# A change to a kernel

A Trainium2 kernel in raw Bass. Each change is traced through the code before it is run; then its result is given, and at the end why.

## The inputs

From the reference program:

~~~python
kernel_name = 'mk_xattn_ffn_d1_seqx_r2_f4ff48'
~~~

The reference program's inputs, by name, type and shape:

~~~text
x: float32 [2, 1024, 512]
ctx_768: float32 [2, 2048, 384]
L0_xattn_ln1_g: float32 [512]
L0_xattn_ln1_b: float32 [512]
L0_xattn_ln2_g: float32 [384]
L0_xattn_ln2_b: float32 [384]
L0_xattn_Wq: float32 [512, 512]
L0_xattn_bq: float32 [512]
L0_xattn_Wk: float32 [384, 512]
L0_xattn_bk: float32 [512]
L0_xattn_Wv: float32 [384, 512]
L0_xattn_bv: float32 [512]
L0_xattn_Wo: float32 [512, 512]
L0_xattn_bo: float32 [512]
L0_ffn_q_node_w: float32 [15, 512]
L0_ffn_q_node_b: float32 [15]
L0_ffn_q_w1: float32 [16, 512, 64]
L0_ffn_q_b1: float32 [16, 64]
L0_ffn_q_w2: float32 [16, 64, 512]
L0_ffn_q_b2: float32 [16, 512]
L0_ffn_k_node_w: float32 [15, 512]
L0_ffn_k_node_b: float32 [15]
L0_ffn_k_w1: float32 [16, 512, 64]
L0_ffn_k_b1: float32 [16, 64]
L0_ffn_k_w2: float32 [16, 64, 512]
L0_ffn_k_b2: float32 [16, 512]
L0_ffn_v_node_w: float32 [15, 512]
L0_ffn_v_node_b: float32 [15]
L0_ffn_v_w1: float32 [16, 512, 64]
L0_ffn_v_b1: float32 [16, 64]
L0_ffn_v_w2: float32 [16, 64, 512]
L0_ffn_v_b2: float32 [16, 512]
~~~

## The kernel

This version passes the check below. Parts that the changes do not touch are left out, as marked.

~~~python
from contextlib import ExitStack
import numpy as np
import concourse.bass as bass
from concourse import mybir
F32 = mybir.dt.float32
F32R = mybir.dt.float32r
F16 = mybir.dt.float16
I32 = mybir.dt.int32
ALU = mybir.AluOpType
ACT = mybir.ActivationFunctionType
AX = mybir.AxisListType
ds = bass.ds
P = 128
BANK = 512
EPS = 1e-5
def build(nc, x, ctx, ln1_g, ln1_b, ln2_g, ln2_b, Wq, bq, Wk, bk, Wv, bv, Wo, bo, trees, out):
    B, SQ, D = x.shape
    SC, DC = ctx.shape[1:]
    E = Wq.shape[1]
    KD, KC, KE = D // P, DC // P, E // P
    TQ, TC = SQ // P, SC // P
    NT = B * TQ
    NODES, _ = trees[0]["node_w"].shape
# ... lines 24 to 29 left out
    XQ_TILES = BANK // P
    HALVES = SQ // BANK
    SBANKS = SC // BANK
    KBANKS = SQ // BANK
    x_rows = x.rearrange("b s d -> (b s) d")
    out_rows = out.rearrange("b s d -> (b s) d")
    ctx_rows = ctx.rearrange("b s d -> (b s) d")
    mid_rows = nc.dram_tensor("mid_rows", [B * SQ, D], F32, kind="Internal").ap()
    norm_rows = nc.dram_tensor("norm_rows", [B * SQ, D], F32, kind="Internal").ap()
# ... lines 39 to 41 left out
    def sb(name, shape, dt=F32):
        return scope.enter_context(nc.sbuf_tensor(name, shape, dt))
    def sem(name):
        return top.enter_context(nc.semaphore(name))
    with top:
        pS = top.enter_context(nc.psum_tensor("pS", [P, 4 * BANK], F32))
        pT = [top.enter_context(nc.psum_tensor(f"pT{i}", [P, BANK], F32)) for i in range(2)]
        pZ = top.enter_context(nc.psum_tensor("pZ", [P, BANK], F32))
        pE = top.enter_context(nc.psum_tensor("pE", [P, BANK], F32))
        def bank(i):
            return pS[:, i * BANK:(i + 1) * BANK]
        ident = sb("ident", [P, P])
# ... lines 54 to 56 left out
        ctxT_lo = sb("ctxT_lo", [P, KC, SC], F32R)
        ctx_hi = sb("ctx_hi", [P, TC, DC], F32R)
        ctx_lo = sb("ctx_lo", [P, TC, DC], F32R)
        M_hi = sb("M_hi", [P, KD, DC], F32R)
        M_lo = sb("M_lo", [P, KD, DC], F32R)
        N_hi = sb("N_hi", [P, KC, D], F32R)
        N_lo = sb("N_lo", [P, KC, D], F32R)
        vectors = ((ln1_g, KD), (ln1_b, KD), (ln2_g, KC), (ln2_b, KC), (bq, KE), (bv, KE))
        NV = sum(k for _, k in vectors)
        columns = sb("columns", [P, NV])
        g1c, b1c, g2c, b2c, bqc, bvc = (
            columns[:, sum(k for _, k in vectors[:i]):sum(k for _, k in vectors[:i + 1])] for i in range(len(vectors)))
        u_col = sb("u_col", [P, KC])
# ... lines 70 to 85 stand in the diff
        wv_raw = sb("wv_raw", [P, KC, E])
        wo_raw = sb("wo_raw", [P, KE, D])
        wqT = sb("wqT", [P, KE, D])
        wkT = sb("wkT", [P, KE, DC])
        wvT = sb("wvT", [P, KE, DC])
        M_full = sb("M_full", [P, KD, DC])
        M_gain = sb("M_gain", [P, KD, DC])
        bvB = sb("bvB", [P, KE, P])
        vector_rows = sb("vector_rows", [NV, P])
# ... lines 95 to 101 stand in the diff
        PT_lo = sb("PT_lo", [P, TC * P], F32R)
        probs = sb("probs", [P, SC])
# ... lines 104 to 108 left out
        zT = sb("zT", [P, DC])
        zT_hi = sb("zT_hi", [P, DC], F32R)
        zT_lo = sb("zT_lo", [P, DC], F32R)
        x_res = sb("x_res", [P, D])
        x_resb = sb("x_resb", [P, D])
        x_mid = sb("x_mid", [P, D])
        x_norm = sb("x_norm", [P, D])
# ... lines 116 to 152 left out
        FT = F * NT
# ... lines 154 to 157 left out
        before = sb("before", [P, P], F16)
# ... lines 159 to 167 left out
        part = sb("part", [P, 2 * FT])
# ... lines 169 to 226 left out
        M_ready = sem("M_ready")
        N_filled = sem("N_filled")
        N_hi_ready = sem("N_hi_ready")
        N_ready = sem("N_ready")
        bvB_ready = sem("bvB_ready")
        bias_filled = sem("bias_filled")
# ... lines 233 to 239 stand in the diff
        half_ready = sem("half_ready")
        c_normed = sem("c_normed")
        c_hi_ready = sem("c_hi_ready")
        c_lo_ready = sem("c_lo_ready")
# ... lines 244 to 251 stand in the diff
        xT_hi_ready = sem("xT_hi_ready")
        xT_lo_ready = sem("xT_lo_ready")
        q_filled = sem("q_filled")
        q_full_ready = sem("q_full_ready")
        q_hi_ready = sem("q_hi_ready")
        q_ready = sem("q_ready")
        scored = sem("scored")
# ... lines 259 to 264 left out
        z_filled = sem("z_filled")
# ... lines 266 to 269 left out
        zT_hi_ready = sem("zT_hi_ready")
        zT_lo_ready = sem("zT_lo_ready")
        res_in = sem("res_in")
        res_ready = sem("res_ready")
        o_filled = sem("o_filled")
        mid_ready = sem("mid_ready")
        mid_norm_step = sem("mid_norm_step")
        mid_normed = sem("mid_normed")
        mid_stored = sem("mid_stored")
        norm_stored = sem("norm_stored")
# ... lines 280 to 345 left out
        def split_product(pe, dst, left, right, first=True, last=True):
            pe.matmul(dst, left[0], right[0], start=first, stop=False)
            pe.matmul(dst, left[0], right[1], start=False, stop=False)
            return pe.matmul(dst, left[1], right[0], start=False, stop=last)
        def at_least(engine, semaphore, value):
            if not (isinstance(value, int) and value <= 0):
                engine.wait_ge(semaphore, value)
        def wait_apart(engine, semaphore, value):
# ... lines 354 to 370 stand in the diff
                    step(i * 4 + (k + 3), (k + 3 + n0) % 4)
# ... lines 372 to 403 left out
        def _(sp):
# ... lines 405 to 408 left out
            for src, k in vectors:
                sp.dma_start(vector_rows[row:row + k, :], src.rearrange("(k p) -> k p", p=P)).then_inc(cols_in, 16)
                row += k
            sp.dma_start(out_bias[:, :], bo.rearrange("(a n) -> a n", a=1).broadcast_to([P, D])).then_inc(cols_in, 16)
            for f, tree in enumerate(trees):
                own = slice(f * NODES, (f + 1) * NODES)
                sp.dma_start(node_raw[own, :], tree["node_w"]).then_inc(node_in, 16)
                sp.dma_start(node_bias[:, own], tree["node_b"].rearrange("(a n) -> a n", a=1).broadcast_to([P, NODES])
# ... lines 417 to 456 stand in the diff
                    sp.dma_start(dst[:, ds(l, n), :], src).then_inc(w2_in, 16)
            def leaf_weights(f):
                tree = trees[f]
                if f == 0:
                    sp.wait_ge(nodes_ready, NT)
                    sp.wait_ge(norm_stored, 16 * NT)
                    sp.wait_ge(mid_stored, 16 * NT)
# ... lines 464 to 516 left out
        def _(pe):
# ... lines 518 to 564 left out
            last.then_inc(bias_filled, 1)
# ... lines 566 to 571 stand in the diff
                    for k in range(KC):
                        last = pe.transpose(pT[slot][:, k * P:(k + 1) * P], c_norm[slot][:, k * P:(k + 1) * P], ident[:, :])
                    last.then_inc(c_turned, 1)
                turn(0, 0)
                turn(1, 1)
# ... lines 577 to 613 stand in the diff
                    last.then_inc(probs_turned, 1)
                def score(n, j):
                    if j == 0:
                        pe.wait_ge(q_ready, n + 1)
                    for c in range(KC):
# ... lines 619 to 638 left out
                def project_out(e):
                    pe.wait_ge(zT_lo_ready, e + 1)
                    for c in range(KC):
                        cols = slice(c * P, (c + 1) * P)
# ... lines 643 to 645 left out
                def turn_norm(e):
                    pe.wait_ge(mid_normed, e + 1)
                    for k in range(KD):
                        last = pe.transpose(pE[:, k * P:(k + 1) * P], x_norm[:, k * P:(k + 1) * P], ident[:, :])
                    last.then_inc(n_turned, 1)
                def score_nodes(e):
                    pe.wait_ge(nT_ready, e + 1)
                    for k in range(KD):
# ... lines 654 to 660 stand in the diff
                        if tail and j == 3:
                            project_out(n - 2)
                        if front:
                            score(n, j)
                        if tail and j == 0:
                            turn_z(n - 2)
# ... lines 667 to 685 stand in the diff
            for f in range(F):
                pe.wait_ge(onehots_ready, 1)
                oh = onehot_h[:, f * W:(f + 1) * W]
                for back in range(1, NT):
                    pe.matmul(bank(f)[:, back * LEAVES:W], ones_h[:, :], oh[:, 0:W - back * LEAVES],
# ... lines 691 to 730 left out
                def step(m, q):
                    edge = isinstance(m, int)
                    if not edge or m < SLOT_TILES:
                        turn_rows(m, q)
                    if not edge or 1 <= m <= SLOT_TILES:
                        first_layer(m - 1, (q + 1) % 2)
                    if edge and m == 2:
                        pe.wait_ge(w2_lo_ready, LEAVES * (f + 1))
                        pe.wait_ge(b2_placed, 32 * (f + 1))
                        pe.wait_ge(hT_ones, 2)
                    if not edge or 2 <= m:
                        second_layer(m - 2, q % 2)
# ... lines 743 to 782 left out
            def step(n, front, back, key):
                if isinstance(n, int) and n in (0, TQ):
                    pe.wait_ge(kT_ready, n + TQ)
                    pe.wait_ge(v_ready, n + TQ)
                for j in range(KBANKS):
                    if back is not None:
                        sturn(n - 1, j)
                    if front is not None:
                        sscore(n, j, front)
                if not isinstance(n, int) or n + 1 < NT:
                    if key:
                        pe.wait_ge(kT_ready, n + TQ)
                    pe.wait_ge(sq_ready, n + 1)
                    turn_query(n + 1)
                if back is not None:
                    sweigh(n - 1, 0, back)
                if key:
                    pe.wait_ge(sq_ready, n + 2)
                    turn_keys(n + TQ)
                if back is not None:
                    sweigh(n - 1, 1, back)
# ... lines 804 to 808 left out
        def _(act):
# ... lines 810 to 824 left out
            def context(b):
                if b:
                    act.wait_ge(z_filled, TQ * b)
                def split(t, slot):
                    act.wait_ge(c_normed, t + (TC * b + 1))
                    nc.scalar.copy(ctx_hi[:, ds(t, 1), :], c_norm[slot][:, :]).then_inc(c_hi_ready, 1)
                    act.wait_ge(c_turned, t + (TC * b + 1))
                    nc.scalar.copy(ctxT_hi[:, :, ds(t * P, P)], pT[slot][:, 0:DC].rearrange("p (k n) -> p k n", k=KC)
                                   ).then_inc(cT_hi_ready, 1)
# ... lines 834 to 862 stand in the diff
                    at_least(act, probs_turned, n * SBANKS)
                    nc.scalar.activation(probs[:, :], pS[:, 0:SC], ACT.Exp, bias=neg_max[:, 0:1], scale=CROSS_SCALE,
                                         accum_out=row_sum[:, ds(n, 1)]).then_inc(exp_ready, 1)
                def z_hi(e):
                    act.wait_ge(zT_ready, (e + 1) * KC)
                    nc.scalar.copy(zT_hi[:, :], zT[:, :]).then_inc(zT_hi_ready, 1)
# ... lines 869 to 893 stand in the diff
                nc.scalar.copy(b2_hi[:, :], b2_raw[:, :]).then_inc(b2_hi_ready, 1)
            def w2_high(f, l, i):
                landed = W2_IN if isinstance(i, int) and i == 0 else i * W2_IN
                act.wait_ge(w2_in, landed + w2_in_before(f))
                nc.scalar.copy(w2_hi[f % 2][:, ds(l, 1), :], w2_wide[f % 2][:, ds(l, 1), :]).then_inc(w2_hi_ready, 1)
# ... lines 899 to 906 left out
            for quad in range(W2_QUADS):
                own = slice(quad * 4, quad * 4 + 4)
# ... lines 909 to 927 left out
                def step(m, q):
                    edge = isinstance(m, int)
                    if not edge or m < SLOT_TILES:
                        take_w1(m, q % 2)
                        rows_T(m, q % 2)
                    if not edge or 1 <= m <= SLOT_TILES:
                        hidden_one(m - 1, (q + 1) % 2)
# ... lines 935 to 942 left out
            def query(n):
                act.wait_ge(sq_turned, n + 1)
                at_least(act, s_scored, n)
                nc.scalar.copy(sq_hi[:, :], pE[:, :]).then_inc(sq_hi_ready, 1)
# ... lines 947 to 956 left out
            def step(n, front, back, key):
                for j in range(KBANKS):
                    if back is not None:
                        sprobs_hi(n - 1, j)
                if front is not None:
                    sexp(n)
                    if not isinstance(n, int) or n + 1 < NT:
                        query(n + 1)
                if key:
                    key_high(n, TQ)
# ... lines 967 to 969 left out
        def _(dve):
# ... lines 971 to 976 left out
            for e in range(KE):
                dve.wait_ge(wT_filled, KE + e + 1)
# ... lines 979 to 989 stand in the diff
            last.then_inc(N_ready, 1)
# ... lines 991 to 1047 stand in the diff
                    dve.wait_ge(PT_hi_ready, n * SBANKS + (j + 1))
                    cols = slice(j * BANK, (j + 1) * BANK)
                    nc.vector.tensor_tensor(PT_lo[:, cols], pT[j % 2][:, :], PT_hi[:, cols].bitcast(F32), ALU.subtract
                                            ).then_inc(PT_ready, 1)
                def row_max(n):
                    dve.wait_ge(scored, n + 1)
# ... lines 1054 to 1063 left out
                def affine(e):
                    dve.wait_ge(z_turned, e + 1)
                    at_least(dve, zT_lo_ready, e)
                    for c in range(KC):
                        cols = slice(c * P, (c + 1) * P)
                        nc.vector.tensor_scalar(zT[:, cols], pE[:, cols], g2c[:, c:c + 1], b2c[:, c:c + 1],
                                                ALU.mult, ALU.add).then_inc(zT_ready, 1)
                def residual(e):
                    dve.wait_ge(o_filled, e + 1)
# ... lines 1073 to 1112 stand in the diff
                count[0] += 1
# ... lines 1114 to 1116 left out
            dve.wait_ge(norm_stored, 16 * NT)
            dve.wait_ge(mid_stored, 16 * NT)
# ... lines 1119 to 1121 left out
            for k in range(len(reach)):
                wide = reach[k][:, :, :].rearrange("p t (n side) -> p t n side", side=2)
                own = right[:, :, 2 ** k - 1:2 ** (k + 1) - 1]
# ... lines 1125 to 1147 left out
            for f in range(F):
                own = place[:, f * NT:(f + 1) * NT, :]
                last = v.tensor_tensor(own, bank(f)[:, 0:NT * LEAVES].rearrange("p (t l) -> p t l", t=NT),
# ... lines 1151 to 1168 left out
            for f in range(F):
                wide = [P, HI_PAD, LEAVES]
                last = v.tensor_tensor(leaf_cmp[:, f * HI_PAD:(f + 1) * HI_PAD, :],
# ... lines 1172 to 1209 left out
                def step(m, q):
                    edge = isinstance(m, int)
                    if not edge or 1 <= m <= SLOT_TILES:
                        hidden(m - 1, (q + 1) % 2)
                    if not edge or 2 <= m:
                        result(m - 2, q % 2)
# ... lines 1216 to 1226 left out
            def query(n):
                dve.wait_ge(sq_hi_ready, n + 1)
                v.tensor_tensor(sq_lo[:, :], pE[:, :], sq_hi[:, :].bitcast(F32), ALU.subtract).then_inc(sq_ready, 1)
# ... lines 1230 to 1249 left out
            def step(n, front, back, key):
                for j in range(KBANKS):
                    if back is not None:
                        sprobs_lo(n - 1, j)
                if front is not None:
                    srow_max(n)
                    if not isinstance(n, int) or n + 1 < NT:
                        query(n + 1)
                if key:
                    key_low(n, TQ)
                if back is not None:
                    result(n - 1)
# ... lines 1262 to 1264 left out
        def _(pool):
            g = nc.gpsimd
            g.memset(ident[:, :], 0.0).then_inc(ident_zero, 1)
            pool.wait_ge(ident_zero, 1)
            g.affine_select(out=ident[:, :], in_=ident[:, :], compare_op=ALU.not_equal, fill=1.0, base=0,
# ... lines 1270 to 1318 stand in the diff
            pool.wait_ge(norm_stored, 16 * NT)
            pool.wait_ge(mid_stored, 16 * NT)
# ... lines 1321 to 1330 left out
            for quad in range(W2_QUADS):
                own = slice(quad * 4, quad * 4 + 4)
# ... lines 1333 to 1365 left out
                def step(m, q):
                    if not isinstance(m, int) or m < SLOT_TILES:
                        gather(m, q)
# ... lines 1369 to 1399 left out
~~~

## The check

Each version is built for the chip and then run in the instruction-level simulator with its race detector on. The run must end, and the outputs must be finite and agree with the reference within bounds. A version can fail by a data race, a semaphore race, a deadlock, NaN or inf, wrong values, a read of memory that it has not written, or a refusal by the build. The simulator fills memory that was never written with NaN and refuses most reads of bytes that still belong to an earlier tile.

## Change 1, to the kernel above

~~~diff
--- before.py
+++ after.py
@@ -70,16 +70,20 @@
         out_bias = sb("out_bias", [P, D])
         nodeT = sb("nodeT", [P, KD, F * NODES])
         node_bias = sb("node_bias", [P, F * NODES])
-        c_raw = [sb(f"c_raw{i}", [P, DC]) for i in range(2)]
+        c_raw = [sb(f"c_raw{i}", [P, DC]) for i in range(4)]
         c_norm = [sb(f"c_norm{i}", [P, DC]) for i in range(2)]
-        x_raw = [sb(f"x_raw{i}", [P, D]) for i in range(2)]
-        x_once = sb("x_once", [P, D])
-        x_twice = [sb(f"x_twice{i}", [P, D]) for i in range(2)]
-        ln_stats = sb("ln_stats", [P, 6])
-        ln_mv = sb("ln_mv", [P, 2])
-        ln_var = sb("ln_var", [P, 1])
-        ln_rstd = sb("ln_rstd", [P, 1])
-        minus_half = sb("minus_half", [P, 1])
+        c_stats = [sb(f"c_stats{i}", [P, 6]) for i in range(2)]
+        c_moments = [sb(f"c_moments{i}", [P, 2]) for i in range(2)]
+        c_mean = sb("c_mean", [P, B * TC])
+        c_var = sb("c_var", [P, B * TC])
+        c_rstd = sb("c_rstd", [P, B * TC])
+        x_raw = sb("x_raw", [P, D])
+        x_hat = sb("x_hat", [P, D])
+        x_stats, mid_stats = sb("x_stats", [P, 6]), sb("mid_stats", [P, 6])
+        x_moments, mid_moments = sb("x_moments", [P, 2]), sb("mid_moments", [P, 2])
+        x_var, mid_var = sb("x_var", [P, 1]), sb("mid_var", [P, 1])
+        x_rstd, mid_rstd = sb("x_rstd", [P, 1]), sb("mid_rstd", [P, 1])
+        minus_half = sb("minus_half", [P, B * TC])
         scope = fold_scope = ExitStack()
         wq_raw = sb("wq_raw", [P, KD, E])
         wk_raw = sb("wk_raw", [P, KC, E])
@@ -95,7 +99,9 @@
         node_raw = sb("node_raw", [F * NODES, D])
         fold_scope.close()
         scope = cross_scope
-        q_full = sb("q_full", [P, KC, SQ])
+        xT_hi = sb("xT_hi", [P, D], F32R)
+        xT_lo = sb("xT_lo", [P, D], F32R)
+        q_full = sb("q_full", [P, KC, P])
         q_hi = sb("q_hi", [P, KC, P], F32R)
         q_lo = sb("q_lo", [P, KC, P], F32R)
         PT_hi = sb("PT_hi", [P, TC * P], F32R)
@@ -233,7 +239,12 @@
         bias_ready = sem("bias_ready")
         c_in0 = sem("c_in0")
         c_in1 = sem("c_in1")
-        c_norm_step = sem("c_norm_step")
+        c_in2 = sem("c_in2")
+        c_in3 = sem("c_in3")
+        c_stats_ready = sem("c_stats_ready")
+        c_moments_ready = sem("c_moments_ready")
+        c_var_ready = sem("c_var_ready")
+        c_var_step = sem("c_var_step")
         c_rooted = sem("c_rooted")
         x_rooted = sem("x_rooted")
         mid_rooted = sem("mid_rooted")
@@ -244,8 +255,7 @@
         c_turned = sem("c_turned")
         cT_hi_ready = sem("cT_hi_ready")
         cT_lo_ready = sem("cT_lo_ready")
-        x_in0 = sem("x_in0")
-        x_in1 = sem("x_in1")
+        x_in = sem("x_in")
         x_norm_step = sem("x_norm_step")
         x_normed = sem("x_normed")
         x_turned = sem("x_turned")
@@ -354,17 +364,15 @@
             engine.wait_ge(semaphore, value)
             if not isinstance(value, int):
                 engine.sem_inc(passed[engine.engine], 1)
-        def layer_norm(dve, dst, src, step, at, rooted, done):
-            nc.vector.bn_stats(ln_stats[:, :], src).then_inc(step, 1)
+        def measure(dve, src, stats, moments, var, step, at, scale=1.0, plus=EPS):
+            nc.vector.bn_stats(stats[:, :], src).then_inc(step, 1)
             wait_apart(dve, step, at + 1)
-            nc.vector.bn_aggr(ln_mv[:, :], ln_stats[:, :]).then_inc(step, 1)
+            nc.vector.bn_aggr(moments[:, :], stats[:, :]).then_inc(step, 1)
             dve.wait_ge(step, at + 2)
-            nc.vector.tensor_scalar(ln_var[:, :], ln_mv[:, 1:2], EPS, None, ALU.add).then_inc(step, 1)
-            dve.wait_ge(rooted, done)
-            return nc.vector.tensor_scalar(dst, src, ln_mv[:, 0:1], ln_rstd[:, 0:1], ALU.subtract, ALU.mult)
-        def root(pool, step, at, rooted):
+            nc.vector.tensor_scalar(var[:, :], moments[:, 1:2], scale, plus, ALU.mult, ALU.add).then_inc(step, 1)
+        def root(pool, rstd, var, step, at, rooted):
             pool.wait_ge(step, at + 3)
-            nc.gpsimd.tensor_tensor(ln_rstd[:, :], ln_var[:, :], minus_half[:, :], ALU.pow).then_inc(rooted, 1)
+            nc.gpsimd.tensor_tensor(rstd[:, :], var[:, :], minus_half[:, 0:1], ALU.pow).then_inc(rooted, 1)
         def walk(engine, step, n0, split_leaf=None, key_tile=None):
             def turn(i):
                 for k in range(4):
@@ -417,40 +425,54 @@
                              ).then_inc(node_in, 16)
             sp.dma_start(wv_raw[:, :, :], Wv.rearrange(blocks, p=P)).then_inc(wv_in, 16)
             sp.dma_start(wo_raw[:, :, :], Wo.rearrange(blocks, p=P)).then_inc(wo_in, 16)
-            def context_in(b):
-                c_in = [c_in0, c_in1]
-                def load(t, slot):
-                    at_least(sp, c_normed, t + (b * TC - 1))
-                    sp.dma_start(c_raw[slot][:, :], ctx_rows[ds((t + b * TC) * P, P), :]).then_inc(c_in[slot], 16)
-                load(0, 0)
-                load(1, 1)
-                with sp.Fori(1, TC // 2) as i:
-                    load(i * 2, 0)
-                    load(i * 2 + 1, 1)
-            def query_in(b):
-                x_in = [x_in0, x_in1]
-                def load(t, slot):
-                    at_least(sp, x_normed, t + (b * TQ - 1))
-                    sp.dma_start(x_raw[slot][:, :], x_rows[ds((t + b * TQ) * P, P), :]).then_inc(x_in[slot], 16)
-                load(0, 0)
-                load(1, 1)
-                with sp.Fori(1, TQ // 2) as i:
-                    load(i * 2, 0)
-                    load(i * 2 + 1, 1)
-            def cross_tail(b):
-                sp.wait_ge(M_ready, 1)
-                sp.wait_ge(N_ready, 1)
-                sp.wait_ge(bias_ready, 1)
-                with sp.Fori(b * TQ, (b + 1) * TQ) as n:
-                    sp.dma_start(x_res[:, :], x_rows[ds(n * P, P), :]).then_inc(res_in, 16)
-                    sp.wait_ge(mid_ready, n + 1)
-                    sp.dma_start(mid_rows[ds(n * P, P), :], x_mid[:, :]).then_inc(mid_stored, 16)
-                    sp.wait_ge(mid_normed, n + 1)
-                    sp.dma_start(norm_rows[ds(n * P, P), :], x_norm[:, :]).then_inc(norm_stored, 16)
-            for b in range(B):
-                context_in(b)
-                query_in(b)
-                cross_tail(b)
+            c_in = [c_in0, c_in1, c_in2, c_in3]
+            def context_load(t, slot):
+                sp.dma_start(c_raw[slot][:, :], ctx_rows[ds(t * P, P), :]).then_inc(c_in[slot], 16)
+            for slot in range(4):
+                context_load(slot, slot)
+            with sp.Fori(1, B * TC // 4) as i:
+                for slot in range(4):
+                    sp.wait_ge(c_stats_ready, i * 4 + (slot - 3))
+                    context_load(i * 4 + slot, slot)
+            def context_first(b):
+                for slot in range(4):
+                    if b:
+                        sp.wait_ge(c_normed, b * TC + slot - 3)
+                    else:
+                        sp.wait_ge(c_stats_ready, B * TC + slot - 3)
+                    context_load(b * TC + slot, slot)
+            def context_rest(b):
+                with sp.Fori(1, TC // 4) as i:
+                    for slot in range(4):
+                        sp.wait_ge(c_normed, i * 4 + (b * TC + slot - 3))
+                        context_load(i * 4 + (b * TC + slot), slot)
+            def query_load(n):
+                at_least(sp, x_normed, n)
+                sp.dma_start(x_raw[:, :], x_rows[ds(n * P, P), :]).then_inc(x_in, 16)
+            def cross_rows(n, query_ahead):
+                if query_ahead:
+                    query_load(n + 3)
+                sp.dma_start(x_res[:, :], x_rows[ds(n * P, P), :]).then_inc(res_in, 16)
+                sp.wait_ge(mid_ready, n + 1)
+                sp.dma_start(mid_rows[ds(n * P, P), :], x_mid[:, :]).then_inc(mid_stored, 16)
+                sp.wait_ge(mid_normed, n + 1)
+                sp.dma_start(norm_rows[ds(n * P, P), :], x_norm[:, :]).then_inc(norm_stored, 16)
+            query_load(0)
+            context_first(0)
+            context_rest(0)
+            query_load(1)
+            query_load(2)
+            sp.wait_ge(M_ready, 1)
+            sp.wait_ge(N_ready, 1)
+            sp.wait_ge(bias_ready, 1)
+            context_first(1)
+            with sp.Fori(0, TQ) as n:
+                cross_rows(n, True)
+            context_rest(1)
+            with sp.Fori(TQ, NT - 3) as n:
+                cross_rows(n, True)
+            with sp.Fori(NT - 3, NT) as n:
+                cross_rows(n, False)
             def leaf_w2(f, l, n):
                 src = trees[f]["w2"][ds(l, n), :, :].rearrange("l h n -> h l n")
                 for dst in (w2_wide[f % 2][0:HID], w2_wide[f % 2][HID:P], w2_once[f % 2][0:HID]):
@@ -566,6 +588,8 @@
             def turn_context(b):
                 if b:
                     pe.wait_ge(PT_ready, SBANKS * TQ * b)
+                pe.wait_ge(xT_lo_ready, b * TQ + 1)
+                pe.wait_ge(q_full_ready, b * TQ + 1)
                 def turn(t, slot):
                     pe.wait_ge(c_normed, t + (TC * b + 1))
                     at_least(pe, cT_lo_ready, t + (TC * b - 1))
@@ -577,37 +601,30 @@
                 with pe.Fori(1, TC // 2) as i:
                     turn(i * 2, 0)
                     turn(i * 2 + 1, 1)
-            def project_queries(b):
-                pe.wait_ge(cT_lo_ready, TC * (b + 1))
-                pe.wait_ge(M_ready, 1)
-                pe.wait_ge(N_ready, 1)
-                pe.wait_ge(bias_ready, 1)
-                for h in range(HALVES):
-                    for tt in range(XQ_TILES):
-                        n = b * TQ + h * XQ_TILES + tt
-                        pe.wait_ge(x_normed, n + 1)
-                        if n % TQ >= 2:
-                            pe.wait_ge(xT_lo_ready, n - 1)
-                        for k in range(KD):
-                            last = pe.transpose(pT[tt % 2][:, k * P:(k + 1) * P], x_twice[tt % 2][:, k * P:(k + 1) * P],
-                                                ident[:, :])
-                        last.then_inc(x_turned, 1)
-                    pe.wait_ge(xT_lo_ready, b * TQ + (h + 1) * XQ_TILES)
-                    if h:
-                        pe.wait_ge(q_full_ready, KC * (b * HALVES + h))
-                    xT_hi = PT_hi[:, :].rearrange("p (k n) -> p k n", k=KD)
-                    xT_lo = PT_lo[:, :].rearrange("p (k n) -> p k n", k=KD)
-                    for c in range(KC):
-                        cols = slice(c * P, (c + 1) * P)
-                        for k in range(KD):
-                            last = split_product(pe, bank(c), (M_hi[:, k, cols], M_lo[:, k, cols]),
-                                                 (xT_hi[:, k, :], xT_lo[:, k, :]), k == 0, k == KD - 1)
-                        last.then_inc(q_filled, 1)
+            def turn_x(n):
+                pe.wait_ge(x_normed, n + 1)
+                for k in range(KD):
+                    last = pe.transpose(pT[0][:, k * P:(k + 1) * P], x_hat[:, k * P:(k + 1) * P], ident[:, :])
+                last.then_inc(x_turned, 1)
+            def project_query(n):
+                pe.wait_ge(xT_lo_ready, n + 1)
+                for c in range(KC):
+                    cols = slice(c * P, (c + 1) * P)
+                    for k in range(KD):
+                        own = slice(k * P, (k + 1) * P)
+                        last = split_product(pe, pT[1][:, cols], (M_hi[:, k, cols], M_lo[:, k, cols]),
+                                             (xT_hi[:, own], xT_lo[:, own]), k == 0, k == KD - 1)
+                last.then_inc(q_filled, 1)
             def cross(b):
                 n0 = b * TQ
                 def turn_probs(n, j):
                     pe.wait_ge(exp_ready, n + 1)
                     at_least(pe, PT_ready, n * SBANKS + (j - 1))
+                    queries = min(n + 2, NT) if isinstance(n, int) else n + 2
+                    if j == 0:
+                        pe.wait_ge(xT_lo_ready, queries)
+                    if j == 1:
+                        pe.wait_ge(q_full_ready, queries)
                     for k in range(4):
                         blk = (4 * j + k) * P
                         last = pe.transpose(pT[j % 2][:, k * P:(k + 1) * P], probs[:, blk:blk + P], ident[:, :])
@@ -654,7 +671,7 @@
                         last = pe.matmul(pE[:, 0:F * NODES], x_normT[:, k * P:(k + 1) * P], nodeT[:, k, :],
                                          start=k == 0, stop=k == KD - 1)
                     last.then_inc(nodes_filled, 1)
-                def step(n, front, back, tail):
+                def step(n, front, back, tail, ahead=True):
                     for j in range(SBANKS):
                         if back:
                             turn_probs(n - 1, j)
@@ -667,19 +684,30 @@
                     for part in range(4):
                         if back:
                             weigh(n - 1, part)
+                        if ahead and part == 0:
+                            turn_x(n + 1)
                         if tail and part == 1:
                             turn_norm(n - 2)
+                        if ahead and part == 2:
+                            project_query(n + 1)
                         if tail and part == 2:
                             score_nodes(n - 2)
                 step(n0, True, False, False)
                 step(n0 + 1, True, True, False)
-                with pe.Fori(n0 + 2, n0 + TQ) as n:
+                with pe.Fori(n0 + 2, n0 + TQ - 1) as n:
                     step(n, True, True, True)
-                step(n0 + TQ, False, True, True)
-                step(n0 + TQ + 1, False, False, True)
+                step(n0 + TQ - 1, True, True, True, ahead=n0 + TQ < NT)
+                step(n0 + TQ, False, True, True, ahead=False)
+                step(n0 + TQ + 1, False, False, True, ahead=False)
+            turn_x(0)
+            pe.wait_ge(M_ready, 1)
+            project_query(0)
             for b in range(B):
                 turn_context(b)
-                project_queries(b)
+                pe.wait_ge(cT_lo_ready, TC * (b + 1))
+                pe.wait_ge(c_lo_ready, TC * (b + 1))
+                pe.wait_ge(N_ready, 1)
+                pe.wait_ge(bias_ready, 1)
                 cross(b)
             pe.wait_ge(route_consts, 3)
             W = NT * LEAVES
@@ -834,29 +862,20 @@
                 with act.Fori(0, TC // 2) as i:
                     split(i * 2, 0)
                     split(i * 2 + 1, 1)
-            def queries(b):
-                for h in range(HALVES):
-                    if h:
-                        act.wait_ge(q_filled, KC * (b * HALVES + h))
-                    xT_hi = PT_hi[:, :].rearrange("p (k n) -> p k n", k=KD)
-                    for tt in range(XQ_TILES):
-                        n = b * TQ + h * XQ_TILES + tt
-                        act.wait_ge(x_turned, n + 1)
-                        if n == 0:
-                            act.wait_ge(M_ready, 1)
-                            act.wait_ge(N_ready, 1)
-                            act.wait_ge(bias_ready, 1)
-                        nc.scalar.copy(xT_hi[:, :, tt * P:(tt + 1) * P], pT[tt % 2][:, :].rearrange("p (k n) -> p k n", k=KD)
-                                       ).then_inc(xT_hi_ready, 1)
+            def x_high(n):
+                act.wait_ge(x_turned, n + 1)
+                at_least(act, q_filled, n)
+                nc.scalar.copy(xT_hi[:, :], pT[0][:, :]).then_inc(xT_hi_ready, 1)
+            def query_high(n):
+                act.wait_ge(q_full_ready, n + 1)
+                at_least(act, scored, n)
+                nc.scalar.copy(q_hi[:, :, :], q_full[:, :, :]).then_inc(q_hi_ready, 1)
             def cross(b):
                 n0 = b * TQ
-                def probs_hi(n, j, first=False):
+                def probs_hi(n, j):
                     act.wait_ge(probs_turned, n * SBANKS + (j + 1))
                     if j == 0:
-                        if first:
-                            act.wait_ge(q_filled, KC * HALVES * (b + 1))
-                        else:
-                            act.wait_ge(z_filled, n)
+                        at_least(act, z_filled, n)
                     nc.scalar.copy(PT_hi[:, j * BANK:(j + 1) * BANK], pT[j % 2][:, :]).then_inc(PT_hi_ready, 1)
                 def exp(n):
                     act.wait_ge(max_ready, n + 1)
@@ -869,25 +888,33 @@
                 def norm_T(e):
                     act.wait_ge(n_turned, e + 1)
                     nc.scalar.copy(x_normT[:, :], pE[:, :]).then_inc(nT_ready, 1)
-                def step(n, front, back, tail, first=False):
+                def step(n, front, back, tail, ahead=True):
                     for j in range(SBANKS):
                         if back:
-                            probs_hi(n - 1, j, first)
+                            probs_hi(n - 1, j)
                         if tail and j == 1:
                             z_hi(n - 2)
+                    if ahead:
+                        x_high(n + 1)
                     if front:
                         exp(n)
                     if tail:
                         norm_T(n - 2)
+                    if ahead:
+                        query_high(n + 1)
                 step(n0, True, False, False)
-                step(n0 + 1, True, True, False, first=True)
-                with act.Fori(n0 + 2, n0 + TQ) as n:
+                step(n0 + 1, True, True, False)
+                with act.Fori(n0 + 2, n0 + TQ - 1) as n:
                     step(n, True, True, True)
-                step(n0 + TQ, False, True, True)
-                step(n0 + TQ + 1, False, False, True)
+                step(n0 + TQ - 1, True, True, True, ahead=n0 + TQ < NT)
+                step(n0 + TQ, False, True, True, ahead=False)
+                step(n0 + TQ + 1, False, False, True, ahead=False)
+            act.wait_ge(M_ready, 1)
+            act.wait_ge(bias_ready, 1)
+            x_high(0)
+            query_high(0)
             for b in range(B):
                 context(b)
-                queries(b)
                 cross(b)
             def b2_high(f):
                 act.wait_ge(b2_in, 16 * (f + 1))
@@ -979,11 +1006,56 @@
                 nc.vector.tensor_copy(wkT[:, e, :], (pT[0], pT[1], pZ, pE)[e][:, 0:DC]).then_inc(wkT_ready, 1)
             dve.wait_ge(node_filled, 1)
             nc.vector.tensor_copy(nodeT[:, :, :].rearrange("p k n -> p (k n)"), pE[:, 0:KD * F * NODES]).then_inc(nodeT_ready, 1)
+            c_in = [c_in0, c_in1, c_in2, c_in3]
+            def context_stats(t, slot):
+                dve.wait_ge(c_in[slot], (t + (4 - slot)) * 4)
+                at_least(dve, c_moments_ready, t - 1)
+                nc.vector.bn_stats(c_stats[slot % 2][:, :], c_raw[slot][:, :]).then_inc(c_stats_ready, 1)
+            def context_moments(t, slot):
+                wait_apart(dve, c_stats_ready, t + 1)
+                at_least(dve, c_var_step, 2 * (t - 1))
+                nc.vector.bn_aggr(c_moments[slot % 2][:, :], c_stats[slot % 2][:, :]).then_inc(c_moments_ready, 1)
+            def context_keep(t, slot):
+                dve.wait_ge(c_moments_ready, t + 1)
+                nc.vector.tensor_copy(c_mean[:, ds(t, 1)], c_moments[slot % 2][:, 0:1]).then_inc(c_var_step, 1)
+                nc.vector.tensor_scalar(c_var[:, ds(t, 1)], c_moments[slot % 2][:, 1:2], EPS, None, ALU.add).then_inc(c_var_step, 1)
+            for t in range(4):
+                context_stats(t, t)
+                context_moments(t, t)
+                context_keep(t, t)
+            with dve.Fori(1, B * TC // 4) as i:
+                for slot in range(4):
+                    context_stats(i * 4 + slot, slot)
+                    context_moments(i * 4 + slot, slot)
+                    context_keep(i * 4 + slot, slot)
             for k in range(KD):
                 dve.wait_ge(M_full_ready, k + 1)
                 nc.vector.tensor_scalar(M_gain[:, k, :], M_full[:, k, :], g1c[:, k:k + 1], None, ALU.mult).then_inc(M_gained, 1)
+            def x_norm_tile(n):
+                dve.wait_ge(x_in, (n + 1) * 16)
+                measure(dve, x_raw[:, :], x_stats, x_moments, x_var, x_norm_step, n * 3, 1.0 + EPS, EPS * EPS)
+            def x_apply(n):
+                dve.wait_ge(x_rooted, n + 1)
+                at_least(dve, x_turned, n)
+                nc.vector.tensor_scalar(x_hat[:, :], x_raw[:, :], x_moments[:, 0:1], x_rstd[:, 0:1],
+                                        ALU.subtract, ALU.mult).then_inc(x_normed, 1)
+            def x_low(n):
+                dve.wait_ge(xT_hi_ready, n + 1)
+                nc.vector.tensor_tensor(xT_lo[:, :], pT[0][:, :], xT_hi[:, :].bitcast(F32), ALU.subtract).then_inc(xT_lo_ready, 1)
+            def query(n):
+                dve.wait_ge(q_filled, n + 1)
+                at_least(dve, q_ready, n)
+                for c in range(KC):
+                    last = nc.vector.tensor_scalar(q_full[:, c, :], pT[1][:, c * P:(c + 1) * P], u_col[:, c:c + 1],
+                                                   g2c[:, c:c + 1], ALU.add, ALU.mult)
+                last.then_inc(q_full_ready, 1)
+            def query_low(n):
+                dve.wait_ge(q_hi_ready, n + 1)
+                nc.vector.tensor_tensor(q_lo[:, :, :], q_full[:, :, :], q_hi[:, :, :].bitcast(F32), ALU.subtract).then_inc(q_ready, 1)
+            x_norm_tile(0)
             dve.wait_ge(M_hi_ready, 1)
             nc.vector.tensor_tensor(M_lo[:, :, :], M_gain[:, :, :], M_hi[:, :, :].bitcast(F32), ALU.subtract).then_inc(M_ready, 1)
+            x_apply(0)
             for c in range(KC):
                 dve.wait_ge(N_hi_ready, c + 1)
                 last = nc.vector.tensor_tensor(N_lo[:, c, :], bank(c), N_hi[:, c, :].bitcast(F32), ALU.subtract)
@@ -991,57 +1063,37 @@
             dve.wait_ge(bias_filled, 1)
             nc.vector.tensor_copy(u_col[:, :], pE[:, 0:KC])
             nc.vector.tensor_tensor(out_bias[:, :], bank(3), out_bias[:, :], ALU.add).then_inc(bias_ready, 1)
+            dve.wait_ge(bias_ready, 1)
+            x_low(0)
+            query(0)
+            query_low(0)
             def context(b):
-                c_in = [c_in0, c_in1]
                 n0 = TC * b
                 def norm(t, slot):
-                    dve.wait_ge(c_in[slot], (t + (n0 + 2 - slot)) * 8)
+                    dve.wait_ge(c_in[slot], (t + (n0 + B * TC + 4 - slot)) * 4)
+                    at_least(dve, c_hi_ready, t + (n0 - 1))
                     at_least(dve, c_lo_ready, t + (n0 - 1))
                     at_least(dve, c_turned, t + (n0 - 1))
-                    layer_norm(dve, c_norm[slot][:, :], c_raw[slot][:, :], c_norm_step, (t + n0) * 3,
-                               c_rooted, t + (n0 + 1)).then_inc(c_normed, 1)
+                    nc.vector.tensor_scalar(c_norm[slot % 2][:, :], c_raw[slot][:, :], c_mean[:, ds(t + n0, 1)],
+                                            c_rstd[:, ds(t + n0, 1)], ALU.subtract, ALU.mult).then_inc(c_normed, 1)
                 def low(t, slot):
                     dve.wait_ge(cT_hi_ready, t + (n0 + 1))
-                    nc.vector.tensor_tensor(ctxT_lo[:, :, ds(t * P, P)], pT[slot][:, 0:DC].rearrange("p (k n) -> p k n", k=KC),
+                    nc.vector.tensor_tensor(ctxT_lo[:, :, ds(t * P, P)], pT[slot % 2][:, 0:DC].rearrange("p (k n) -> p k n", k=KC),
                                             ctxT_hi[:, :, ds(t * P, P)].bitcast(F32), ALU.subtract).then_inc(cT_lo_ready, 1)
+                if b == 0:
+                    dve.wait_ge(c_rooted, 1)
                 norm(0, 0)
                 norm(1, 1)
                 low(0, 0)
-                with dve.Fori(1, TC // 2) as i:
-                    norm(i * 2, 0)
-                    low(i * 2 - 1, 1)
-                    norm(i * 2 + 1, 1)
-                    low(i * 2, 0)
-                low(TC - 1, 1)
-            def queries(b):
-                x_in = [x_in0, x_in1]
-                xT_hi = PT_hi[:, :].rearrange("p (k n) -> p k n", k=KD)
-                xT_lo = PT_lo[:, :].rearrange("p (k n) -> p k n", k=KD)
-                def low(n):
-                    q, cols = n % 2, slice(n % XQ_TILES * P, (n % XQ_TILES + 1) * P)
-                    dve.wait_ge(xT_hi_ready, n + 1)
-                    nc.vector.tensor_tensor(xT_lo[:, :, cols], pT[q][:, :].rearrange("p (k n) -> p k n", k=KD),
-                                            xT_hi[:, :, cols].bitcast(F32), ALU.subtract).then_inc(xT_lo_ready, 1)
-                for h in range(HALVES):
-                    for tt in range(XQ_TILES):
-                        n = b * TQ + h * XQ_TILES + tt
-                        q = n % 2
-                        dve.wait_ge(x_in[q], 16 * (n // 2 + 1))
-                        layer_norm(dve, x_once[:, :], x_raw[q][:, :], x_norm_step, 7 * n,
-                                   x_rooted, 2 * n + 1).then_inc(x_norm_step, 1)
-                        dve.wait_ge(x_norm_step, 7 * n + 4)
-                        at_least(dve, x_turned, n - 1)
-                        layer_norm(dve, x_twice[q][:, :], x_once[:, :], x_norm_step, 7 * n + 4,
-                                   x_rooted, 2 * n + 2).then_inc(x_normed, 1)
-                        if tt:
-                            low(n - 1)
-                    low(n)
-                    for c in range(KC):
-                        dve.wait_ge(q_filled, KC * (b * HALVES + h) + c + 1)
-                        if b and c == h == 0:
-                            dve.wait_ge(q_ready, TQ * b)
-                        nc.vector.tensor_scalar(q_full[:, c, h * BANK:(h + 1) * BANK], bank(c), u_col[:, c:c + 1],
-                                                g2c[:, c:c + 1], ALU.add, ALU.mult).then_inc(q_full_ready, 1)
+                norm(2, 2)
+                low(1, 1)
+                norm(3, 3)
+                low(2, 2)
+                with dve.Fori(1, TC // 4) as i:
+                    for slot in range(4):
+                        norm(i * 4 + slot, slot)
+                        low(i * 4 + (slot - 1), (slot - 1) % 4)
+                low(TC - 1, 3)
             def cross(b):
                 n0 = b * TQ
                 def probs_lo(n, j):
@@ -1073,40 +1125,53 @@
                     dve.wait_ge(res_ready, e + 1)
                     at_least(dve, mid_stored, e * 16)
                     nc.vector.tensor_tensor(x_mid[:, :], pE[:, :], x_resb[:, :], ALU.add).then_inc(mid_ready, 1)
+                def measure_mid(e):
+                    dve.wait_ge(mid_ready, e + 1)
+                    measure(dve, x_mid[:, :], mid_stats, mid_moments, mid_var, mid_norm_step, e * 3)
                 def norm_mid(e):
-                    dve.wait_ge(mid_ready, e + 1)
+                    dve.wait_ge(mid_rooted, e + 1)
                     at_least(dve, norm_stored, e * 16)
                     at_least(dve, n_turned, e)
-                    layer_norm(dve, x_norm[:, :], x_mid[:, :], mid_norm_step, e * 3,
-                               mid_rooted, e + 1).then_inc(mid_normed, 1)
+                    nc.vector.tensor_scalar(x_norm[:, :], x_mid[:, :], mid_moments[:, 0:1], mid_rstd[:, 0:1],
+                                            ALU.subtract, ALU.mult).then_inc(mid_normed, 1)
                 def nodes(e):
                     dve.wait_ge(nodes_filled, e + 1)
                     nc.vector.tensor_tensor(node_scores[:, ds(e, 1), :], pE[:, 0:F * NODES], node_bias[:, :], ALU.add
                                             ).then_inc(nodes_ready, 1)
-                def step(n, front, back, tail):
+                def step(n, front, back, tail, ahead=True):
                     for j in range(SBANKS):
                         if back:
                             probs_lo(n - 1, j)
                         if tail and j == 1:
                             affine(n - 2)
+                        if ahead and j == 1:
+                            x_norm_tile(n + 1)
+                        if ahead and j == 2:
+                            x_apply(n + 1)
                     if tail:
                         residual(n - 2)
+                        measure_mid(n - 2)
                     if front:
                         row_max(n)
                     if tail:
                         norm_mid(n - 2)
+                    if ahead:
+                        x_low(n + 1)
+                        query(n + 1)
+                        query_low(n + 1)
+                    if tail:
                         nodes(n - 2)
                     if back:
                         normalise(n - 1)
                 step(n0, True, False, False)
                 step(n0 + 1, True, True, False)
-                with dve.Fori(n0 + 2, n0 + TQ) as n:
+                with dve.Fori(n0 + 2, n0 + TQ - 1) as n:
                     step(n, True, True, True)
-                step(n0 + TQ, False, True, True)
-                step(n0 + TQ + 1, False, False, True)
+                step(n0 + TQ - 1, True, True, True, ahead=n0 + TQ < NT)
+                step(n0 + TQ, False, True, True, ahead=False)
+                step(n0 + TQ + 1, False, False, True, ahead=False)
             for b in range(B):
                 context(b)
-                queries(b)
                 cross(b)
             count = [0]
             def then(instruction):
@@ -1270,49 +1335,40 @@
                             pattern=[[-1, P]], channel_multiplier=1).then_inc(ident_ready, 1)
             g.memset(minus_half[:, :], -0.5).then_inc(half_ready, 1)
             pool.wait_ge(half_ready, 1)
+            pool.wait_ge(c_var_step, 2 * B * TC)
+            g.tensor_tensor(c_rstd[:, :], c_var[:, :], minus_half[:, :], ALU.pow).then_inc(c_rooted, 1)
+            def x_root(n):
+                root(pool, x_rstd, x_var, x_norm_step, n * 3, x_rooted)
+            def tail(e):
+                pool.wait_ge(res_in, (e + 1) * 16)
+                at_least(pool, mid_ready, e)
+                g.tensor_tensor(x_resb[:, :], x_res[:, :], out_bias[:, :], ALU.add).then_inc(res_ready, 1)
+                pool.wait_ge(zT_hi_ready, e + 1)
+                g.tensor_tensor(zT_lo[:, :], zT[:, :], zT_hi[:, :].bitcast(F32), ALU.subtract).then_inc(zT_lo_ready, 1)
+            def mid_root(e):
+                root(pool, mid_rstd, mid_var, mid_norm_step, e * 3, mid_rooted)
+            x_root(0)
             for b in range(B):
-                def context_root(t):
-                    root(pool, c_norm_step, (t + TC * b) * 3, c_rooted)
                 def low(t, slot):
                     wait_apart(pool, c_hi_ready, t + (TC * b + 1))
                     g.tensor_tensor(ctx_lo[:, ds(t, 1), :], c_norm[slot][:, :], ctx_hi[:, ds(t, 1), :].bitcast(F32),
                                     ALU.subtract).then_inc(c_lo_ready, 1)
-                context_root(0)
-                context_root(1)
-                low(0, 0)
-                with pool.Fori(1, TC // 2) as i:
-                    context_root(i * 2)
-                    low(i * 2 - 1, 1)
-                    context_root(i * 2 + 1)
+                with pool.Fori(0, TC // 2) as i:
                     low(i * 2, 0)
-                low(TC - 1, 1)
-                with pool.Fori(b * TQ, (b + 1) * TQ) as n:
-                    root(pool, x_norm_step, n * 7, x_rooted)
-                    root(pool, x_norm_step, n * 7 + 4, x_rooted)
-                def take_query(n, t):
-                    at_least(pool, scored, n)
-                    g.tensor_copy(q_hi[:, :, :], q_full[:, :, ds(t * P, P)]).then_inc(q_hi_ready, 1)
-                    wait_apart(pool, q_hi_ready, n + 1)
-                    g.tensor_tensor(q_lo[:, :, :], q_full[:, :, ds(t * P, P)], q_hi[:, :, :].bitcast(F32), ALU.subtract
-                                    ).then_inc(q_ready, 1)
-                def tail(e):
-                    pool.wait_ge(res_in, (e + 1) * 16)
-                    at_least(pool, mid_ready, e)
-                    g.tensor_tensor(x_resb[:, :], x_res[:, :], out_bias[:, :], ALU.add).then_inc(res_ready, 1)
-                    pool.wait_ge(zT_hi_ready, e + 1)
-                    g.tensor_tensor(zT_lo[:, :], zT[:, :], zT_hi[:, :].bitcast(F32), ALU.subtract).then_inc(zT_lo_ready, 1)
-                def mid_root(e):
-                    root(pool, mid_norm_step, e * 3, mid_rooted)
+                    low(i * 2 + 1, 1)
                 n0 = b * TQ
-                pool.wait_ge(q_full_ready, KC * HALVES * (b + 1))
-                take_query(n0, 0)
-                take_query(n0 + 1, 1)
-                take_query(n0 + 2, 2)
+                x_root(n0 + 1)
+                x_root(n0 + 2)
                 with pool.Fori(0, TQ - 3) as t:
                     tail(t + n0)
-                    take_query(t + (n0 + 3), t + 3)
+                    x_root(t + (n0 + 3))
                     mid_root(t + n0)
-                for e in range(n0 + TQ - 3, n0 + TQ):
+                e = n0 + TQ - 3
+                tail(e)
+                if b + 1 < B:
+                    x_root(n0 + TQ)
+                mid_root(e)
+                for e in range(n0 + TQ - 2, n0 + TQ):
                     tail(e)
                     mid_root(e)
             pool.wait_ge(nodes_ready, NT)
~~~

### Trace

1. Hunks in order.
- Buffers: c_raw goes from 2 to 4. New: c_stats, c_moments, c_mean, c_var, c_rstd. x_raw becomes one buffer, and x_hat replaces x_once and x_twice. Statistics are split into x_ and mid_ sets; minus_half is widened to B*TC.
- Cross scope: xT_hi and xT_lo get their own buffers; q_full shrinks to one tile.
- Semaphores: c_in2, c_in3, c_stats_ready, c_moments_ready, c_var_ready, c_var_step, and one x_in.
- Helpers: layer_norm becomes measure; root takes its buffers as arguments.
- SP: context is loaded twice (statistics, then normalise); queries are loaded by query_load, mostly inside cross_rows.
- PE: turn_x (pT[0]) and project_query (pT[1]) move into the cross steps.
- ACT: x_high and query_high. DVE: statistics pass, x_norm_tile, x_apply, x_low, query, query_low, measure_mid.
- Pool: one c_rstd root, x_root per tile, and no take_query.

2. Context semaphores. A statistics load of tile i*4+slot waits for c_stats_ready at `i * 4 + (slot - 3)`, which is the previous tile of that slot plus one. DVE waits for `(t + (4 - slot)) * 4`: t=0 gives 16, t=5 with slot 1 gives 32. In the second pass `(t + (n0 + B * TC + 4 - slot)) * 4` adds B*TC/4 earlier loads of 16 each, which matches. context_first(0) waits for B*TC+slot-3, the last statistics reader of the slot; context_first(1) waits for the c_normed of tile TC-4+slot. These counts agree.

3. Are the statistics ordered on DVE? bn_stats(t) waits for c_moments_ready t-1, so tile t-2 is aggregated. bn_aggr waits for c_var_step 2*(t-1), so tile t-2 is kept. c_mean is read as a scalar after `dve.wait_ge(c_rooted, 1)`, and Pool raised that only after c_var_step reached 2*B*TC. The Trainium skill warns that the vector engine's drain does not protect a same-engine read after write; here a semaphore does.

4. First query. SP loads x tile 0 and DVE measures it with x_norm_step 3. Pool's x_root(0) follows the c_rstd root, so x_apply(0) gives x_normed = 1. PE's turn_x(0) comes after bias_filled in PE's order. DVE waits for bias_ready, ACT runs x_high(0), then come x_low, project_query(0), query(0), query_high(0), query_low(0). turn_context(0) waits for xT_lo_ready 1 and q_full_ready 1, both reached. There is no cycle here.

5. Can turn_x or project_query overwrite pT while it is read? In step n, turn_x(n+1) waits for x_normed n+2. DVE raises that at j == 2, after probs_lo(n-1, 2), which itself waited for PT_hi_ready; so both readers of pT[0] are done. project_query(n+1) waits for xT_lo_ready n+2, raised after probs_lo(n-1, 3), which frees pT[1]. In the other direction turn_probs waits for xT_lo_ready at j=0 and q_full_ready at j=1, both at tile n+1 in step n, values produced in step n-1.

6. x statistics reuse. bn_aggr for tile n+1 overwrites x_moments that x_apply(n) reads. Load n+1 waits for x_normed n+1 and x_norm_tile(n+1) waits for that load, so the order holds. For mid, residual(e+1) waits for res_ready e+2, which needs the x_res load issued after `sp.wait_ge(mid_normed, n + 1)`; x_mid and mid_moments are therefore free.

7. How far ahead does SP demand queries? `query_load(n)` has `at_least(sp, x_normed, n)`, and cross_rows(n) calls `query_load(n + 3)` before the x_res load. So x_res(n) is issued only once x_normed >= n+3, meaning x_apply(n+2) is done. DVE executes x_apply(n+2) in step n+1, at j == 2. The x_res(n) load is needed by residual(n), in step n+2. In the steady state the order is sound. Trip n=0: x_normed 3 comes in step 1, and Pool's x_root(2) precedes the first tail. Middle trip n=2: x_normed 5 comes from x_apply(4) in step 3. Its root is issued at Pool t=1, after tail(1), which needs x_res(1), already issued. These trips complete.

8. Last trips of `with sp.Fori(0, TQ) as n: cross_rows(n, True)`. The unconditional context_first(1) means that a second batch exists, so NT >= 2*TQ. At n = TQ-2 the wait is x_normed >= TQ+1. DVE's step n0+TQ-1 of batch 0 has `ahead=n0 + TQ < NT`, true, so it runs x_apply(TQ), and x_normed becomes TQ+1. Pool supplies it through `if b + 1 < B: x_root(n0 + TQ)`. The trip passes.

9. At n = TQ-1 the call is query_load(TQ+2), waiting for x_normed >= TQ+2, so x_apply(TQ+1) must finish. Which step runs that? cross(0) has ahead steps 0 to TQ-1, covering tiles 1 to TQ. Steps TQ and TQ+1 carry `ahead=False`. With tile 0 the total in batch 0 is TQ+1. Tile TQ+1 is normalised first in cross(1), at step n0 = TQ, after DVE has left cross(0) and done context(1).

10. Can DVE leave cross(0)? Its step TQ+1 has tail true and runs residual(TQ-1), which has `dve.wait_ge(res_ready, e + 1)`, value TQ. Pool raises res_ready to TQ in tail(TQ-1), after `pool.wait_ge(res_in, (e + 1) * 16)`, value 16*TQ. res_in reaches that only from the x_res(TQ-1) DMA, which stands in cross_rows(TQ-1) behind query_load(TQ+2). SP waits for x_normed TQ+2, which DVE can raise only after res_ready TQ. The cycle is SP to DVE to Pool to SP.

11. Is there an escape? x_normed is incremented only in x_apply in the printed code, and x_res only in cross_rows. The value n+3 is a register value, so at_least issues the wait. Pool's x_root(TQ+1) also stands after tail(TQ-1) and mid_root(TQ-1) of batch 0, so it is blocked by the same load.

12. Remaining places. q_full is rewritten after `at_least(dve, q_ready, n)`; q_hi waits for scored n; xT_hi waits for q_filled n. c_norm is protected by the added c_hi_ready wait together with c_lo_ready and c_turned. The ALU.pow operands of Pool lie in SBUF. Nothing there fails before the stall.

13. Weighing: the context counts, bank handovers and statistics close. The cycle at cross_rows(TQ-1) depends on no timing and is met on every schedule at the end of batch 0. The forecast is that the kernel will stall with SP waiting for x_normed TQ+2, DVE for res_ready TQ and Pool for res_in 16*TQ.

Verdict before the run: it deadlocks (chance of passing: 3 in 100).

### Result

The version deadlocked.

~~~text
DeadlockException: Deadlock detected!
simulate(): machine quiescent with 43 timeline(s) still parked — deadlock:
  core 0 I-1615: parked on SemWait { wait: SyncWait { sync_type: semaphore, id: 168, ant_name: Some("zT_lo_ready"), wait_mode: sem_ge_imm, wait_value: Some(8), wait_reg: None }, receive_overhead_ns: 29 }
  core 0 I-1632: parked on DeviceAcqu
~~~

## Trying a fix

Step 10 found this cycle. The wait on zT_lo_ready for 8 is `project_out(7)`, tile TQ-1 of batch 0: Pool's `tail(TQ-1)` raises that count only after `res_in` reaches 16*TQ, whose DMA stands behind `query_load(TQ+2)`. The message is cut inside its second timeline. A repair must postpone that query load until `context_rest(1)` is issued.

~~~diff
--- before.py
+++ after.py
@@ -467,7 +467,9 @@
             sp.wait_ge(bias_ready, 1)
             context_first(1)
-            with sp.Fori(0, TQ) as n:
+            with sp.Fori(0, TQ - 1) as n:
                 cross_rows(n, True)
+            cross_rows(TQ - 1, False)
             context_rest(1)
+            query_load(TQ + 2)
             with sp.Fori(TQ, NT - 3) as n:
                 cross_rows(n, True)
~~~

The residual load of tile TQ-1 now depends on no query, so batch 0 can drain and `context_rest(1)` can feed `context(1)`. Then `x_apply(TQ+1)` raises `x_normed` to TQ+2 and releases the postponed load, which `x_root(TQ+2)` needs only in the following step. Load order and the `x_in` counts stay the same. The remaining risk is a race or a count in `context(1)` or `cross(1)`, which the first run never reached. Chance of passing: 85 in 100.

The patched version passed the check.

The pass confirms that the postponed load closes the cycle and that batch 1 completes; the patched version was not run on a chip. It cures the fault and gives up nothing: `x_normed` cannot reach TQ+2 before `context_rest(1)` is issued, so the moved load could not have started earlier. "depends on no query" is false: `query_load(TQ + 1)` still precedes that row load. "Load order" holds among the query loads, but not for the whole queue: there the load of tile TQ+2 now comes after the last row load of batch 0 and after `context_rest(1)`. "must postpone" holds only for this queue and buffer, with the order on DVE and Pool left as it is. That 8 means tile TQ-1 assumes TQ is 8.

## Why change 1 failed

The rule comes from the code: an in-order queue must not wait for a count that only its own later instructions make reachable. Here both the residual load and `context_rest(1)` stood behind the wait, so loading the residual row first inside `cross_rows` would not have been enough.

Before the change, `query_in(b)` issued a batch's query loads before `cross_tail(b)`, and never asked for the next batch. A chip would hang too (not run); the Trainium skill's page on debugging hangs lists unsatisfiable semaphore waits as a cause.

The trace in hindsight. Steps 9 and 10 decided it.

Step 13 is false in "DVE for res_ready TQ": `residual` first runs `dve.wait_ge(o_filled, e + 1)`, and PE fills that tile only in `project_out(TQ-1)`, behind its wait for zT_lo_ready TQ. DVE therefore parks on o_filled TQ, and the cycle also runs through PE, which step 10 omits.

Step 5 is false in "both at tile n+1 in step n": `turn_probs(n - 1, j)` waits for the count n+1, which is tile n.

The first run says nothing about cross(1); the pass of the patched version settles that it completes in the simulator.

To carry over. When a load is prefetched several tiles ahead on the same queue as the current tile's loads, run the last trip before each batch boundary and check that the awaited count can be reached without anything queued behind the wait, the next batch's context loads included.
